# A change to a kernel

A Trainium2 kernel in raw Bass. Each change is traced through the code before it is run; then its result is given, and at the end why.

## The inputs

From the reference program:

~~~python
kernel_name = 'mk_cond_resid_d2_seqx_r4_0dcb30'
~~~

The reference program's inputs, by name, type and shape:

~~~text
x: float32 [2, 1024, 256]
cond_1024: float32 [2, 256]
L0_cond_Wx: float32 [256, 1024]
L0_cond_Wh: float32 [256, 1024]
L0_cond_b: float32 [1024]
L1_cond_weight: float32 [256, 256]
~~~

## The kernel

This version passes the check below.

~~~python
import concourse.bass as bass
from concourse import mybir
from contextlib import ExitStack
P = 128
F32 = mybir.dt.float32
ACT = mybir.ActivationFunctionType
ALU = mybir.AluOpType
def build(nc, x, cond, Wx, Wh, b, w, out):
    B, SEQ, D = x.shape
    K = D // P
    TD = 1
    G = 4
    Q = P // G
    T = Q // B // TD
    ROWS = T * B
    SETS = 2
    NB = 4
    BODY = NB * T
    R = BODY
    NBODY = SEQ // BODY
    I_, F_, O_, G_ = range(G)
    NU, NF = 3 * B, 2 * B
    NT = NU + NF + B
    SEL = ([(3 * bb + 1, G_, bb) for bb in range(B)] + [(3 * bb + 2, I_, bb) for bb in range(B)]
           + [(NU + 2 * bb + 1, F_, bb) for bb in range(B)] + [(NU + NF + bb, O_, bb) for bb in range(B)])
    CW, C0 = 16, 3
    XSTEP = 1
    YSTEPS = list(range(4, 10))
    YDONE = YSTEPS[-1] + 1
    WARM = 2
    XS = 64
    TM = 64
    HC = 2 * K
    ctx = ExitStack()
    with ctx:
        def sb(name, shape):
            return ctx.enter_context(nc.sbuf_tensor(name, shape, F32))
        def sem(name):
            return ctx.enter_context(nc.semaphore(name))
        wx_sb = sb("wx_sb", [P, K, G * D])
        wh_sb = sb("wh_sb", [P, K, G * D])
        bias_sb = sb("bias_sb", [P, G * D])
        ready = sb("ready", [P, HC])
        ones = sb("ones", [P, Q])
        ident = sb("ident", [P, P])
        sel = sb("sel", [P, T, NT])
        xin = sb("xin", [P, D])
        xT = sb("xT", [P, K, SEQ + R, B])
        xblk = sb("xblk", [P, SETS, K, T, B])
        hst = sb("hst", [P, SETS, K, T * (Q + B)])
        xn = sb("xn", [P, K, B, R])
        gates = sb("gates", [P, K, P])
        ucst = sb("ucst", [P, NU])
        cell = sb("cell", [P, K, CW])
        tanhc = sb("tanhc", [P, K, B])
        condT = sb("condT", [P, K, B])
        ysq = sb("ysq", [P, K, B])
        yscale = sb("yscale", [P, K, B])
        w_sb = sb("w_sb", [P, K, D])
        wsq = sb("wsq", [P, K, D])
        dm = sb("dm", [P, B, D])
        wmod = sb("wmod", [P, B, K, D])
        ores = sb("ores", [P, NBODY + 1, D])
        pA = [[ctx.enter_context(nc.psum_tensor(f"pA{s}{j}", [P, 512], F32)) for j in range(K)] for s in range(SETS)]
        pT = [ctx.enter_context(nc.psum_tensor(f"pT{j}", [P, 512], F32)) for j in range(K)]
        pX = [ctx.enter_context(nc.psum_tensor(f"pX{s}", [P, 512], F32)) for s in range(2)]
        s_wx, s_wh, s_b, s_c, s_w, s_out = (sem(n) for n in ("s_wx", "s_wh", "s_b", "s_c", "s_w", "s_out"))
        s_x = sem("s_x")
        s_ms, s_id, s_xT, s_xTc, s_scale, s_setup = (sem(n) for n in ("s_ms", "s_id", "s_xT", "s_xTc", "s_scale", "s_setup"))
        s_xb, s_fill, s_hcopied = (sem(n) for n in ("s_xb", "s_fill", "s_hcopied"))
        s_a = [sem(f"s_a{j}") for j in range(K)]
        s_sa = [sem(f"s_sa{j}") for j in range(K)]
        s_t = [sem(f"s_t{j}") for j in range(K)]
        s_u = [sem(f"s_u{j}") for j in range(K)]
        s_cell = [sem(f"s_cell{j}") for j in range(K)]
        s_kept = [sem(f"s_kept{j}") for j in range(K)]
        s_th = [sem(f"s_th{j}") for j in range(K)]
        s_h = [sem(f"s_h{j}") for j in range(K)]
        s_ysq, s_dmp, s_sqrt, s_dm, s_wm, s_xn, s_y, s_yc, s_yd = (
            sem(n) for n in ("s_ysq", "s_dmp", "s_sqrt", "s_dm", "s_wm", "s_xn", "s_y", "s_yc", "s_yd"))
        block = ctx.enter_context(nc.Block())
        def chunk(q, j):
            return slice(q * D + j * P, q * D + (j + 1) * P)
        def hcols(ls, j):
            blk, t = divmod(ls, T)
            return hst[:, blk % SETS, j, (Q + B) * t:(Q + B) * t + B]
        @block.sync
        def _(sp):
            def load(body):
                for bb in range(B):
                    sp.dma_start(xin[bb * R:(bb + 1) * R, :], x[bb, bass.ds(body * R, R), :]).then_inc(s_x, 16)
            def store(body):
                for bb in range(B):
                    sp.dma_start(out[bb, bass.ds(body * R, R), :],
                                 ores[bb * R:(bb + 1) * R, bass.ds(body + 1, 1), :].rearrange("p o d -> p (o d)")).then_inc(s_out, 16)
            load(0)
            sp.dma_start(w_sb[:, :, :], w.rearrange("(k p) o -> p k o", p=P)).then_inc(s_w, 16)
            sp.dma_start(wx_sb[:, :, :], Wx.rearrange("(k p) g -> p k g", p=P)).then_inc(s_wx, 16)
            for body in (1, 2):
                sp.wait_ge(s_xT, K * body)
                load(body)
            with sp.Fori(1, NBODY - 2) as it:
                sp.wait_ge(s_xT, it * K + 2 * K)
                load(it + 2)
                sp.wait_ge(s_yc, it + 1)
                store(it - 1)
            sp.wait_ge(s_xT, NBODY * K)
            load(NBODY - 1)
            for body in range(NBODY - 3, NBODY):
                sp.wait_ge(s_yc, body + 2)
                store(body)
            sp.wait_ge(s_out, 16 * B * NBODY)
        @block.gpsimd
        def _(pool):
            pool.memset(ident[:, :], 0.0).then_inc(s_ms, 1)
            pool.wait_ge(s_ms, 1)
            pool.affine_select(out=ident[:, :], in_=ident[:, :], compare_op=ALU.not_equal, fill=1.0,
                               base=0, pattern=[[-1, P]], channel_multiplier=1).then_inc(s_id, 1)
            for n in range(HC):
                pool.memset(ready[:, n:n + 1], 0.0).then_inc(s_hcopied, 1)
            pool.wait_ge(s_xTc, K)
            pool.tensor_copy(xblk[:, 0, :, :, :], xT[:, :, 0:T, :]).then_inc(s_xb, 1)
            with pool.Fori(0, NBODY) as it:
                for n in range(NB):
                    st = n % SETS
                    blk = it * NB + n
                    pool.wait_ge(s_fill, blk + 1)
                    pool.wait_ge(s_hcopied, blk * HC + HC)
                    if n == NB - 1:
                        pool.wait_ge(s_xTc, it * K + 2 * K)
                    pool.tensor_copy(xblk[:, 1 - st, :, :, :], xT[:, :, bass.ds((it * NB + (n + 1)) * T, T), :]).then_inc(s_xb, 1)
                    for j in range(K):
                        pool.wait_ge(s_h[j], (it * NB + (n + 1)) * T + 1)
                    if n == 0:
                        pool.wait_ge(s_y, it + 1)
                    for j in range(K):
                        diag = [hst[:, m, j, :].rearrange("p (t c) -> p t c", c=Q + B)[:, :, 0:B] for m in range(SETS)]
                        xnj = xn[:, j, :, n * T:(n + 1) * T].rearrange("p b t -> p t b")
                        pool.tensor_tensor(xnj[:, 0:T - 1, :], xblk[:, st, j, 0:T - 1, :],
                                           diag[st][:, 1:T, :], ALU.add).then_inc(s_hcopied, 1)
                        pool.tensor_tensor(xnj[:, T - 1:T, :], xblk[:, st, j, T - 1:T, :],
                                           diag[1 - st][:, 0:1, :], ALU.add).then_inc(s_hcopied, 1)
        @block.scalar
        def _(act):
            for bb in range(B):
                act.dma_start(condT[:, :, bb], cond[bb, :].rearrange("(k p) -> p k", p=P),
                              allow_slow_non_contiguous=True).then_inc(s_c, 16)
            act.wait_ge(s_setup, 1)
            act.dma_start(bias_sb[0:1, :], b.rearrange("(a n) -> a n", a=1)).then_inc(s_b, 16)
            act.dma_start(wh_sb[:, :, :], Wh.rearrange("(k p) g -> p k g", p=P)).then_inc(s_wh, 16)
            act.wait_ge(s_dmp, 1)
            act.activation(dm[:, :, :], pX[0][:, :].rearrange("p (b d) -> p b d", b=B), ACT.Sqrt).then_inc(s_sqrt, 1)
            def result(slot):
                act.wait_ge(s_y, slot + 1)
                act.activation(ores[:, bass.ds(slot, 1), :].rearrange("p o d -> p (o d)"), pX[0][:, 0:D], ACT.Copy).then_inc(s_yc, 1)
            with act.Fori(0, NBODY) as it:
                i = it * BODY
                for ls in range(BODY):
                    st, t = divmod(ls, T)
                    st %= SETS
                    for j in range(K):
                        act.wait_ge(s_a[j], i + (ls + 1))
                        for lo in range(0, P, TM):
                            act.activation(gates[:, j, lo:lo + TM], pA[st][j][:, lo:lo + TM], ACT.Sigmoid).then_inc(s_sa[j], 1)
                    for j in range(K):
                        act.wait_ge(s_cell[j], i + (ls + 1))
                        act.activation(tanhc[:, j, :], pT[j][:, NT + 1:NT + NF:2], ACT.Tanh, scale=2.0).then_inc(s_th[j], 1)
                    if ls == YDONE:
                        result(it)
            result(NBODY)
        @block.tensor
        def _(pe):
            def transposes(k):
                pe.transpose(pX[1][:, k * P:(k + 1) * P], xin[:, k * P:(k + 1) * P], ident[:, :]).then_inc(s_xT, 1)
            pe.wait_ge(s_id, 1)
            pe.wait_ge(s_x, 16 * B)
            for k in range(K):
                transposes(k)
            pe.wait_ge(s_ysq, 1)
            for bb in range(B):
                for k in range(K):
                    last = pe.matmul(pX[0][:, bb * D:(bb + 1) * D], ysq[:, k, bb:bb + 1].broadcast_to([P, P]), wsq[:, k, :],
                                     start=(k == 0), stop=(k == K - 1))
            last.then_inc(s_dmp, 1)
            def fill(st, j, part):
                for q in range(G):
                    d = pA[st][j][q * Q:(q + 1) * Q, 0:P]
                    if part > 0:
                        d = pA[st][j][q * Q:q * Q + ROWS, 0:P]
                    if part == 0:
                        last = pe.matmul(d, ones[:, :], bias_sb[:, chunk(q, j)], start=True, stop=False, skip_group_check=True)
                    else:
                        last = pe.matmul(d, xblk[:, st, part - 1, :, :], wx_sb[:, part - 1, chunk(q, j)], start=False,
                                         stop=False, skip_group_check=True)
                return last
            FILLS = [(j, part) for j in range(K) for part in range(1 + K)]
            def rec(st, t, j, k, lo=0, hi=P):
                M = B * (t + 1)
                for q in range(G):
                    last = pe.matmul(pA[st][j][q * Q:q * Q + M, lo:hi], hst[:, st, k, Q * t:Q * t + M],
                                     wh_sb[:, k, q * D + j * P + lo:q * D + j * P + hi],
                                     start=False, stop=True, skip_group_check=True)
                return last
            pe.wait_ge(s_scale, 3)
            pe.wait_ge(s_xb, 1)
            for j, part in FILLS:
                last = fill(0, j, part)
            last.then_inc(s_fill, 1)
            LAYER = ([(k, wmod, lo) for k in range(K) for lo in range(0, D, P)] + [(k, ident, k * P) for k in range(K)])
            def layer(n):
                k, what, lo = LAYER[n]
                for bb in range(B):
                    rhs = ident[:, :] if what is ident else wmod[:, bb, k, lo:lo + P]
                    last = pe.matmul(pX[0][bb * R:(bb + 1) * R, lo:lo + P], xn[:, k, bb, :], rhs, start=(n == 0),
                                     stop=(n == len(LAYER) - 1), skip_group_check=True)
                if n == len(LAYER) - 1:
                    last.then_inc(s_y, 1)
            with pe.Fori(0, NBODY) as it:
                i = it * BODY
                for ls in range(BODY):
                    blk, t = divmod(ls, T)
                    st = blk % SETS
                    pe.wait_ge(s_h[0], i + (ls + 1))
                    rec(st, t, 0, 0)
                    rec(st, t, 1, 0, 0, XS)
                    pe.wait_ge(s_h[1], i + (ls + 1))
                    rec(st, t, 0, 1).then_inc(s_a[0], 1)
                    rec(st, t, 1, 0, XS, P)
                    rec(st, t, 1, 1).then_inc(s_a[1], 1)
                    for j in range(K):
                        pe.wait_ge(s_kept[j], i + (ls + 1))
                        for n in range(P // TM):
                            lo = n * TM
                            pe.wait_ge(s_sa[j], (i + ls) * (P // TM) + (n + 1))
                            last = pe.matmul(pT[j][lo:lo + TM, 0:NT], gates[:, j, lo:lo + TM], sel[:, t, :], start=True, stop=True)
                        last.then_inc(s_t[j], 1)
                    work = 0
                    n = t - (T - len(FILLS))
                    if n >= 0:
                        work = 1
                        if n == 0:
                            pe.wait_ge(s_xb, it * NB + (blk + 2))
                        last = fill(1 - st, *FILLS[n])
                        if n == len(FILLS) - 1:
                            last.then_inc(s_fill, 1)
                    if ls == XSTEP:
                        pe.wait_ge(s_x, it * (16 * B) + 2 * 16 * B)
                        for k in range(K):
                            transposes(k)
                    if ls in YSTEPS:
                        work = 1
                        if ls == YSTEPS[0]:
                            pe.wait_ge(s_hcopied, it * (NB * HC) + HC)
                        layer(YSTEPS.index(ls))
                    for _ in range(WARM - work):
                        pe.matmul(pX[0 if ls < YSTEPS[0] else 1][0:Q, 3 * P:4 * P], ones[:, :], wh_sb[:, 0, 0:P], start=True, stop=True)
            pe.wait_ge(s_hcopied, (NBODY * NB + 1) * HC)
            for n in range(len(LAYER)):
                layer(n)
        @block.vector
        def _(dve):
            dve.memset(bias_sb[:, :], 0.0).then_inc(s_setup, 1)
            dve.memset(ones[:, :], 1.0).then_inc(s_scale, 1)
            dve.memset(hst[:, :, :, :], 0.0).then_inc(s_setup, 1)
            dve.memset(sel[:, :, :], 0.0).then_inc(s_setup, 1)
            dve.memset(cell[:, :, :], 0.0).then_inc(s_setup, 1)
            dve.memset(ucst[:, :], 0.0).then_inc(s_setup, 1)
            dve.wait_ge(s_setup, 5)
            dve.memset(ucst[:, 0:NU:3], 1.0)
            dve.memset(ucst[:, 1:NU:3], -0.5).then_inc(s_setup, 1)
            dve.wait_ge(s_id, 1)
            for n, q, bb in SEL:
                dve.tensor_copy(sel[:, :, n], ident[:, q * Q + bb:(q + 1) * Q:B])
            dve.memset(xn[:, :, :, :], 0.0).then_inc(s_setup, 1)
            def untangle(k, row):
                dve.wait_ge(s_xT, row // R * K + K)
                dve.tensor_copy(xT[:, k, bass.ds(row, R), :].rearrange("p t b -> p b t"),
                                pX[1][:, k * P:(k + 1) * P].rearrange("p (b t) -> p b t", b=B)).then_inc(s_xTc, 1)
            for k in range(K):
                untangle(k, 0)
            dve.wait_ge(s_c, 16 * B)
            dve.tensor_scalar(yscale[:, :, :], condT[:, :, :], 1.0 / D ** 0.5, None, ALU.mult).then_inc(s_yd, 1)
            dve.wait_ge(s_yd, 1)
            dve.tensor_tensor(ysq[:, :, :], yscale[:, :, :], yscale[:, :, :], ALU.mult).then_inc(s_yd, 1)
            dve.wait_ge(s_yd, 2)
            dve.wait_ge(s_w, 16)
            dve.tensor_tensor(wsq[:, :, :], w_sb[:, :, :], w_sb[:, :, :], ALU.mult).then_inc(s_ysq, 1)
            dve.wait_ge(s_wx, 16)
            dve.wait_ge(s_wh, 16)
            dve.wait_ge(s_b, 16)
            gsl = slice(G_ * D, (G_ + 1) * D)
            dve.tensor_scalar(bias_sb[:, gsl], bias_sb[:, gsl], 2.0, None, ALU.mult)
            dve.tensor_scalar(wx_sb[:, :, gsl], wx_sb[:, :, gsl], 2.0, None, ALU.mult).then_inc(s_scale, 1)
            dve.tensor_scalar(wh_sb[:, :, gsl], wh_sb[:, :, gsl], 2.0, None, ALU.mult).then_inc(s_scale, 1)
            dve.wait_ge(s_sqrt, 1)
            dve.reciprocal(dm[:, :, :], dm[:, :, :]).then_inc(s_dm, 1)
            dve.wait_ge(s_dm, 1)
            for bb in range(B):
                for k in range(K):
                    dve.scalar_tensor_tensor(out=wmod[:, bb, k, :], in0=w_sb[:, k, :], scalar=yscale[:, k, bb:bb + 1],
                                             in1=dm[:, bb, :], op0=ALU.mult, op1=ALU.mult).then_inc(s_wm, 1)
            dve.wait_ge(s_wm, B * K)
            for j in range(K):
                dve.memset(tanhc[:, j, :], 0.0).then_inc(s_kept[j], 1)
                dve.tensor_copy(hcols(0, j), condT[:, j, :]).then_inc(s_h[j], 1)
            with dve.Fori(0, NBODY) as it:
                i = it * BODY
                for ls in range(BODY):
                    blk, t = divmod(ls, T)
                    if t == T - 1:
                        dve.wait_ge(s_hcopied, it * (NB * HC) + (blk + 1) * HC)
                    for step, j in (("u", 0), ("cell", 0), ("u", 1), ("h", 0), ("cell", 1), ("keep", 0), ("h", 1), ("keep", 1)):
                        if step == "u":
                            dve.wait_ge(s_t[j], i + (ls + 1))
                            dve.tensor_tensor_scan(cell[:, j, C0:C0 + 11:2], pT[j][:, 0:NU], ucst[:, :], 0.0,
                                                   ALU.mult, ALU.add).then_inc(s_u[j], 1)
                        elif step == "cell":
                            dve.wait_ge(s_u[j], i + (ls + 1))
                            dve.tensor_tensor_scan(pT[j][:, NT:NT + NF], pT[j][:, NU:NU + NF],
                                                   cell[:, j, C0 + 1:C0 + 11:3], 0.0, ALU.mult, ALU.add).then_inc(s_cell[j], 1)
                        elif step == "keep":
                            dve.wait_ge(s_cell[j], i + (ls + 1))
                            dve.tensor_copy(cell[:, j, C0 + 1:C0 + 8:6], pT[j][:, NT + 1:NT + NF:2]).then_inc(s_kept[j], 1)
                        else:
                            dve.wait_ge(s_th[j], i + (ls + 1))
                            dve.tensor_tensor(hcols(ls + 1, j), tanhc[:, j, :], pT[j][:, NU + NF:NT], ALU.mult).then_inc(s_h[j], 1)
                    if ls == XSTEP + 1:
                        for k in range(K):
                            untangle(k, (it + 1) * R)
_INS = ['x', 'cond_1024', 'L0_cond_Wx', 'L0_cond_Wh', 'L0_cond_b', 'L1_cond_weight']
_OUTS = [((2, 1024, 256), 'float32')]
def kernel(**inputs):
    import numpy as _np
    import concourse.bacc as _bacc
    from concourse import mybir as _mybir
    from concourse.bass_utils import run_bass_kernel_spmd as _run
    nc = _bacc.Bacc("TRN2", target_bir_lowering=False, num_devices=1)
    arrays, args = {}, []
    for name in _INS:
        a = _np.ascontiguousarray(inputs[name])
        arrays[f"in_{name}_dram"] = a
        args.append(nc.dram_tensor(f"in_{name}_dram", a.shape, _mybir.dt.from_np(a.dtype), kind="ExternalInput").ap())
    for i, (shape, dtype) in enumerate(_OUTS):
        dt = _mybir.dt.from_np(_np.dtype(dtype))
        args.append(nc.dram_tensor(f"out_{i}_dram", shape, dt, kind="ExternalOutput").ap())
    build(nc, *args)
    r = _run(nc, [arrays], core_ids=[0])
    got = tuple(r.results[0][f"out_{i}_dram"] for i in range(len(_OUTS)))
    return got[0]
~~~

## The check

Each version is built for the chip and then run in the instruction-level simulator with its race detector on. The run must end, and the outputs must be finite and agree with the reference within bounds. A version can fail by a data race, a semaphore race, a deadlock, NaN or inf, wrong values, a read of memory that it has not written, or a refusal by the build. The simulator fills memory that was never written with NaN and refuses most reads of bytes that still belong to an earlier tile. The race detector takes semaphore waits and drains, with what follows from them, as order. Queue order serves between TensorE's matmuls and transposes, except in the row-tile case below; on another engine it does not order a compute instruction's write after an earlier compute instruction's read, whatever the distance. It also counts as data races, when nothing orders them, two engines on one PSUM bank and 32-partition quadrant, reads included; two matmuls from different row tiles of one tiling mode into one bank and quadrant; and two Pool instructions in which different Q7 cores both read or both write the same 16 partitions, the cores being counted from each operand's start partition. A wait on an engine's compute instruction covers its earlier compute instructions. Most reads of SBUF or PSUM bytes last written under another tensor's name are refused, padding included.

## Change 1, to the kernel above

~~~diff
--- before.py
+++ after.py
@@ -8,13 +8,13 @@
 def build(nc, x, cond, Wx, Wh, b, w, out):
     B, SEQ, D = x.shape
     K = D // P
-    TD = 1
+    TD = 2
     G = 4
     Q = P // G
     T = Q // B // TD
     ROWS = T * B
     SETS = 2
-    NB = 4
+    NB = 8
     BODY = NB * T
     R = BODY
     NBODY = SEQ // BODY
@@ -25,10 +25,10 @@
            + [(NU + 2 * bb + 1, F_, bb) for bb in range(B)] + [(NU + NF + bb, O_, bb) for bb in range(B)])
     CW, C0 = 16, 3
     XSTEP = 1
-    YSTEPS = list(range(4, 10))
+    YSTEPS = [8, 9, 16, 17, 24, 25]
     YDONE = YSTEPS[-1] + 1
     WARM = 2
-    XS = 64
+    XS = 80
     TM = 64
     HC = 2 * K
     ctx = ExitStack()
@@ -270,7 +270,7 @@
             dve.memset(ucst[:, 1:NU:3], -0.5).then_inc(s_setup, 1)
             dve.wait_ge(s_id, 1)
             for n, q, bb in SEL:
-                dve.tensor_copy(sel[:, :, n], ident[:, q * Q + bb:(q + 1) * Q:B])
+                dve.tensor_copy(sel[:, :, n], ident[:, q * Q + bb:q * Q + ROWS:B])
             dve.memset(xn[:, :, :, :], 0.0).then_inc(s_setup, 1)
             def untangle(k, row):
                 dve.wait_ge(s_xT, row // R * K + K)
~~~

### Trace

1. Hunks in order.
 - `TD` 1→2 gives Q=32, T=32//2//2... written out: `T = Q // B // TD` = 8 (was 16) and ROWS=16 (was 32). `NB` 4→8 keeps BODY=64, R=64, NBODY=16. Touched: `sel`, `xblk`, `hst` shapes, block counts on s_fill, s_xb, s_hcopied, and the `pA` rows.
 - `YSTEPS` 4..9 → 8, 9, 16, 17, 24, 25. YDONE becomes 26. Touched: `pX` banks, s_y, s_yc, `xn`.
 - `XS` 64→80: column split of `rec` on `pA[st][1]`.
 - The `sel` copy source now ends at `q * Q + ROWS`.

2. `sel` copy: is the source as long as the destination? `sel[:, :, n]` has T=8 elements. `ident[:, q*32+bb : q*32+16 : 2]` has 8 for bb=0 and 8 for bb=1. Equal, and inside `ident`.

3. Rows 16..31 of each quadrant: are they written before Sigmoid reads them? Part 0 of `fill` writes all Q=32 rows from `ones` with start=True, so they hold the bias. Parts 1 and 2 write 16 rows, matching 8×2 columns of `xblk`. `sel` is zero there, so they contribute nothing.

4. `hst` windows: `rec` reads columns 32t..34t+2. At t=7 that is 224..240, with h at 238..240. The previous h sits at 204..206, outside. The row length is 8×34=272. Zeros elsewhere come from the memset. Shapes are sound.

5. `FILLS` has K·(1+K)=6 entries and n = t−2, so fills run at t=2..7, the last at t=7. The block is complete before the next one begins. `LAYER` has 4+2=6 entries, matching six YSTEPS.

6. `XS`=80: columns 0..80 and 80..128 cover all 128, each inside one bank. Both k halves still reach every column before `s_a[1]` rises.

7. `pX` banks: do warm matmuls disturb the layer? For ls<8 they write `pX[0]`; n=0 of the layer restarts with start=True at ls=8. From ls=8 they write `pX[1]`. The DVE `untangle` reads `pX[1]` at ls=2, and PE's `s_h[0]` wait at ls=3 and later covers those reads. The ACT read of `pX[0]` at ls=26 precedes the next body's warm writes through later `s_sa` waits. No conflict.

8. Pool's body 0: who can let block n=0 finish? The lines are `if n == 0: pool.wait_ge(s_y, it + 1)`, placed before the adds of n=0. s_y rises only in `if n == len(LAYER) - 1: last.then_inc(s_y, 1)`, which is now issued at ls=25. Pool therefore stays in block 0 until PE reaches ls=25.

9. Does PE need a later Pool block before ls=25? At t=2 of block blk, PE runs `pe.wait_ge(s_xb, it * NB + (blk + 2))`.
 - Block 0, ls=2: needs 2. The preloop copy gives 1, and Pool's n=0 copy (before the s_y wait, needing s_fill≥1 and s_hcopied≥4, both met) gives 2. It passes.
 - ls=7: fill completes and s_fill=2.
 - ls=8 and 9: layers 0 and 1 need s_hcopied≥4, met by the four `ready` memsets.
 - Block 1, ls=10: needs s_xb≥3. The third increment is the copy in Pool's n=1, which follows n=0's wait for s_y≥1 in Pool's stream.
 PE at ls=10 waits for Pool, and Pool waits for PE at ls=25. The cycle closes.

10. Is there another source for s_xb or s_y? s_xb is incremented only by the preloop copy and the Pool loop copy; s_y only by `layer`. The `layer` calls after the loop are later still. With the old constants, block 1's fill began at t=10, ls=26, well after layer end at ls=9, so the old order did not cross.

11. DVE has a second crossing: at ls=15, `dve.wait_ge(s_hcopied, ...(blk + 1) * HC)` needs 8. The memsets give 4, and the other 4 come from Pool's n=0 adds behind s_y. PE at ls=16 needs `s_h[0]`≥17, which DVE would only produce at ls=15. Even without step 9 the run would stop here.

12. Weighing: shapes, `sel`, bank use and the `XS` split close, and no race or illegal operand was found before ls=10. The stop in step 9 depends on no timing, since each stream's own order forces it in the first body. The forecast is a hang: PE on s_xb≥3, Pool on s_y≥1, with the other engines stalling behind them.

Verdict before the run: it deadlocks (chance of passing: 2 in 100).

### Result

The version deadlocked.

~~~text
DeadlockException: Deadlock detected!
simulate(): machine quiescent with 43 timeline(s) still parked — deadlock:
  core 0 I-1700: parked on SemWait { wait: SyncWait { sync_type: semaphore, id: 113, ant_name: Some("s_xb"), wait_mode: sem_ge_reg, wait_value: None, wait_reg: Some("PE_tmp_1697") }, receive_overhead_ns: 29 }
  core 0 I-174: parked on SemWait { wait: SyncWait { sync_type: semaphore, id: 138, ant_name: Some("s_y"), wait_mode: sem_ge_reg, wait_value: None, wait_reg: Some("Pool_tmp_171") }, receive_overhead_ns: 35 }
  core 0 I-4380: parked on SemWait { wait: SyncWait { sync_type: semaphore, id: 120, ant_name: Some("s_t0"), wait_mode: sem_ge_reg, wait_value: None, wait_reg: Some("DVE_tmp_4377") }, receive_overhead_ns: 7 }
[cut]
~~~

## Trying a fix

Step 9 found it: I-1700 is PE at `ls` 10 needing `s_xb`≥3; I-174 is Pool needing `s_y`≥1; I-4380, on `s_t0`, follows. The message is cut and prints no wait values. The `YSTEPS` line must end the layer by `ls` 9.

~~~diff
--- before.py
+++ after.py
@@ -26,5 +26,5 @@
     CW, C0 = 16, 3
     XSTEP = 1
-    YSTEPS = [8, 9, 16, 17, 24, 25]
+    YSTEPS = list(range(4, 10))
     YDONE = YSTEPS[-1] + 1
     WARM = 2
~~~

The sixth layer call now raises `s_y` at `ls` 9, so Pool can finish block 0 and make its next `xblk` copy before PE waits at `ls` 10. The same adds bring `s_hcopied` to 8 for DVE at `ls` 15. Warm matmuls enter `pX[1]` at `ls` 4, after the `s_h` wait that covers `untangle`. The shorter blocks, `sel` and `XS` recount cleanly; a fault hidden later in the run is the remaining risk. Chance of passing: 91 in 100.

The patched version passed the check.

The run passes: ending the layer at ls=9 cures the cycle, with no added wait. It was not run on a chip. `XS = 80` passed only together with the rest. The patch gives up the spread of the layer over blocks. At ls=4 to 7 a fill and a layer call now share a step, and the second `work = 1` counts them as one, so a warm matmul still follows; `work += 1` would count both.

## Why change 1 failed

The rule is that a wait can be met only if the instruction that raises its semaphore does not itself stand behind that wait, through any chain of engine streams. The code gives it: each stream runs in order and no other instruction raises either semaphore in time.

Before the change the layer ended at ls=9 and block 1's fill began at ls=26, which protected the same waits. A chip would hang too, since the Trainium skill on debugging hangs names unsatisfiable semaphore waits as a cause (not run).

The trace in hindsight. The forecast was right. Step 9 decided it, with step 8 supplying Pool's side; the message confirms both parked waits.

Step 7 has one false detail: "PE's `s_h[0]` wait at ls=3 and later covers those reads". At ls=3 PE needs `s_h[0]`≥4, given by DVE's "h" at ls=2, which is issued before `untangle`. The first covering wait is at ls=4, for 5. Warm writes to `pX[1]` begin at ls=8 in the failing version, so its conclusion holds. In the patched version they begin at ls=4, behind that covering wait.

Step 11's second crossing recounts correctly: DVE at ls=15 needs `s_hcopied`≥8, half of it behind `s_y`, while PE needs `s_h[0]`≥17 at ls=16. The failing run stops before it; the patched version lacks it, since `s_y` rises at ls=9.

To carry over. When block length or the steps of a deferred layer change, recount for every engine which waits fall before the step that raises the layer's semaphore. Check that none needs an increment queued behind another engine's wait for that same raise; an increment behind a wait for an earlier raise is harmless.
